# A change to a kernel

A Trainium2 kernel in raw Bass. Each change is traced through the code before it is run; then its result is given, and at the end why.

## The reference

~~~python
import numpy as np
import jax
import jax.numpy as jnp
def _softmax(x, axis=-1):
    return jax.nn.softmax(x, axis=axis)
def _gelu(x):
    return jax.nn.gelu(x, approximate=True)
def _silu(x):
    return jax.nn.silu(x)
def _sigmoid(x):
    return jax.nn.sigmoid(x)
def _layernorm(x, axis=-1, eps=1e-05):
    m = jnp.mean(x, axis=axis, keepdims=True)
    v = jnp.var(x, axis=axis, keepdims=True)
    return (x - m) / jnp.sqrt(v + eps)
def _scatter_add(tgt, idx, src, axis=0):
    return tgt.at[idx].add(src)
def _segment_sum(src, seg, n):
    return jax.ops.segment_sum(src, seg, n)
kernel_name = 'mk_sandwich_d1_jaxref_r4_d23767'
def setup_inputs(seed: int=0):
    np.random.seed(seed)
    _w = jnp.asarray
    def _L0_attn_setup():
        import jax, jax.numpy as jnp
        import numpy as np
        def log_g(x):
            return jnp.where(x >= 0, jnp.log(jax.nn.relu(x) + 0.5), -jax.nn.softplus(-x))
        key = jax.random.key(seed)
        k1, k2, k3 = jax.random.split(key, 3)
        B, S, D = (4, 1024, 512)
        D_INNER = int(D * 1.5)
        x = jax.random.normal(k1, (B, S, D), dtype=jnp.float32)
        w_hg = jax.random.normal(k2, (D, 2 * D_INNER), dtype=jnp.float32) * D ** (-0.5)
        w_out = jax.random.normal(k3, (D_INNER, D), dtype=jnp.float32) * D_INNER ** (-0.5)
        return {'x': x, 'w_hg': w_hg, 'w_out': w_out}
    _L0_attn_in = _L0_attn_setup()
    def _L0_ffn_setup():
        import jax, jax.numpy as jnp
        import numpy as np
        NUM_EXPERTS = 8
        TOP_K = 2
        EMB = 512
        MLP = 1024
        B, S = (4, 256)
        key = jax.random.key(seed)
        ks = jax.random.split(key, 5)
        scale_x = 1.0
        return {'x': jax.random.normal(ks[0], (B, S, EMB), dtype=jnp.float32), 'gate_kernel': jax.random.normal(ks[1], (EMB, NUM_EXPERTS), dtype=jnp.float32) / np.sqrt(EMB), 'w0_kernel': jax.random.normal(ks[2], (NUM_EXPERTS, EMB, MLP), dtype=jnp.float32) / np.sqrt(EMB), 'w1_kernel': jax.random.normal(ks[3], (NUM_EXPERTS, EMB, MLP), dtype=jnp.float32) / np.sqrt(EMB), 'wo_kernel': jax.random.normal(ks[4], (NUM_EXPERTS, MLP, EMB), dtype=jnp.float32) / np.sqrt(MLP)}
    _L0_ffn_in = _L0_ffn_setup()
    _d = {'L0_attn_x': _L0_attn_in['x'], 'L0_attn_w_hg': _L0_attn_in['w_hg'], 'L0_attn_w_out': _L0_attn_in['w_out'], 'L0_ffn_gate_kernel': _L0_ffn_in['gate_kernel'], 'L0_ffn_w0_kernel': _L0_ffn_in['w0_kernel'], 'L0_ffn_w1_kernel': _L0_ffn_in['w1_kernel'], 'L0_ffn_wo_kernel': _L0_ffn_in['wo_kernel']}
    _x0 = _d['L0_attn_x']
    _d['L0_attn_x'] = jax.random.normal(jax.random.fold_in(jax.random.key(seed), 1), (2, 1024, 512), dtype=_x0.dtype)
    del _x0
    return _d
def reference(L0_attn_x, L0_attn_w_hg, L0_attn_w_out, L0_ffn_gate_kernel, L0_ffn_w0_kernel, L0_ffn_w1_kernel, L0_ffn_wo_kernel):
    def _L0_attn_ref(x, w_hg, w_out):
        import jax, jax.numpy as jnp
        import numpy as np
        def log_g(x):
            return jnp.where(x >= 0, jnp.log(jax.nn.relu(x) + 0.5), -jax.nn.softplus(-x))
        hg = jnp.einsum('bsd,de->bse', x, w_hg)
        hidden, gate = jnp.split(hg, 2, axis=-1)
        log_coeffs = -jax.nn.softplus(gate)
        log_z = -jax.nn.softplus(-gate)
        log_values = log_z + log_g(hidden)
        a_star = jnp.cumsum(log_coeffs, axis=1)
        log_h = a_star + jax.lax.cumlogsumexp(log_values - a_star, axis=1)
        h = jnp.exp(log_h)
        out = jnp.einsum('bse,ed->bsd', h, w_out)
        return out
    def _L0_ffn_ref(x, gate_kernel, w0_kernel, w1_kernel, wo_kernel):
        import jax, jax.numpy as jnp
        import numpy as np
        NUM_EXPERTS = 8
        TOP_K = 2
        EMB = 512
        MLP = 1024
        B, S = (4, 256)
        gate_logits = jnp.einsum('bsd,de->bse', x, gate_kernel)
        top_k_weights, top_k_indices = jax.lax.top_k(gate_logits, TOP_K)
        top_k_weights = jax.nn.softmax(top_k_weights.astype(jnp.float32), axis=-1).astype(x.dtype)
        one_hot = jax.nn.one_hot(top_k_indices, NUM_EXPERTS, dtype=x.dtype)
        combine = jnp.einsum('bsk,bske->bse', top_k_weights, one_hot)
        h0 = jnp.einsum('bsd,edm->bsem', x, w0_kernel)
        h1 = jnp.einsum('bsd,edm->bsem', x, w1_kernel)
        inter = jax.nn.silu(h0) * h1
        out = jnp.einsum('bse,bsem,emd->bsd', combine, inter, wo_kernel)
        return out
    x = L0_attn_x
    x = x + _layernorm(_L0_attn_ref(_layernorm(x, axis=-1), L0_attn_w_hg, L0_attn_w_out), axis=-1)
    x = x + _layernorm(_L0_ffn_ref(_layernorm(x, axis=-1), L0_ffn_gate_kernel, L0_ffn_w0_kernel, L0_ffn_w1_kernel, L0_ffn_wo_kernel), axis=-1)
    return x
_drawn_inputs = setup_inputs
def setup_inputs(seed=0):
    import zlib
    import numpy as np
    out = dict(_drawn_inputs(seed))
    spreads = {}
    factors = {}
    for name, (base, spread) in spreads.items():
        noise = np.random.default_rng([zlib.crc32(name.encode()), seed]).standard_normal(out[name].shape)
        drawn = base * np.exp(spread * noise) if base else spread * noise
        out[name] = jnp.asarray(drawn.astype(out[name].dtype))
    for name, factor in factors.items():
        out[name] = (out[name] * factor).astype(out[name].dtype)
    return out
~~~

## The kernel

This version passes the check below. Parts that the changes do not touch are left out, as marked.

~~~python
from contextlib import ExitStack
import concourse.bass as bass
from concourse import mybir
F32 = mybir.dt.float32
F32R = mybir.dt.float32r
BF16 = mybir.dt.bfloat16
F16 = mybir.dt.float16
I32 = mybir.dt.int32
U32 = mybir.dt.uint32
ALU = mybir.AluOpType
ACT = mybir.ActivationFunctionType
AX = mybir.AxisListType
D = 512
DI = 768
NT = 16
# ... lines 16 to 25 stand in the diff
        self.sem = sems
        self.q = {k: [] for k in ("pe", "act", "dve", "pool", "sp")}
# ... lines 28 to 30 left out
    def wait(self, eng, *tokens):
# ... lines 32 to 39 left out
    def raw(self, eng, fn):
# ... lines 41 to 45 left out
    def do(self, eng, fn, *tokens, sem=None, by=1):
        self.wait(eng, *tokens)
        name = sem or eng
        self.q[eng].append(lambda e, s=self.sem[name]: fn(e).then_inc(s, by))
        return self.count(eng, name, by)
    def dma(self, eng, fn, sem, *tokens):
        return self.do(eng, fn, *tokens, sem=sem, by=16)
    def only_if(self, flag, ready, body):
        for eng in self.q:
            self.wait(eng, ready)
        at = {k: len(v) for k, v in self.q.items()}
        seen = {k: dict(v) for k, v in self.seen.items()}
        before = dict(self.n)
        outer, self.raised = self.raised, {k: {} for k in self.q}
        body()
        for eng, ops in self.q.items():
# ... lines 62 to 65 left out
            def run(e, eng=eng, inner=inner, raised=dict(self.raised[eng])):
# ... lines 67 to 70 left out
                with e.Else():
                    for name, by in raised.items():
                        if before.get(name, 0):
                            e.wait_ge(self.sem[name], before[name])
                        if eng == "pool" and name != "pool":
                            e.inc_swdge_sem([self.sem[name]], [by], mode="add")
# ... lines 77 to 81 left out
def build(nc, x_in, whg_in, wout_in, gate_in, w0_in, w1_in, wo_in, out):
    ctx = ExitStack()
    with ctx:
        def sb(name, shape, dt=F32):
            return ctx.enter_context(nc.sbuf_tensor(name, shape, dt))
        FR = sb("FR", [128, 28672], F32R)
        X = sb("X", [128, NT, D])
# ... lines 89 to 96 stand in the diff
        pidx = sb("pidx", [128, 1])
        upper = sb("upper", [128, 128], BF16)
        onesb = sb("onesb", [128, 128], BF16)
        onesf = sb("onesf", [128, 8])
        half = sb("half", [128, 1])
# ... lines 102 to 108 stand in the diff
        EM = sb("EM", [128, E])
        gate = sb("gate", [128, 4, E])
        mx = sb("mx", [128, NT, 8])
        mi = sb("mi", [128, NT, 8], U32)
        st = sb("st", [128, 4, 6])
        mv = sb("mv", [128, NT, 2])
        ve = sb("ve", [128, NT])
        rs = sb("rs", [128, NT])
# ... lines 117 to 122 left out
        cum = sb("cum", [128, NG + 1, E], BF16)
# ... lines 124 to 128 left out
        hotB = sb("hotB", [128, 8, 128], F16)
        hotA = sb("hotA", [128, 8, 2, 128], F16)
        acch = hotA[:, 0:2, :, :].rearrange("p n s c -> p (n s c)")[:, 0:384]
        cnt = sb("cnt", [128, 2, E], I32)
        cc = sb("cc", [128, E])
# ... lines 134 to 146 stand in the diff
        names += [f"st{i}" for i in range(4)] + [f"raw{q}" for q in range(NQ)]
        names += ["sc0", "sc1"] + [f"y{i}" for i in range(NT)] + [f"o{i}" for i in range(4)]
        P = Program({n: ctx.enter_context(nc.semaphore("s_" + n)) for n in names})
# ... lines 150 to 156 left out
        xn, yb = at(RM, 9216, 2, 512), at(RM, 10240, 4, 512)
        RW = at(RM, 0, 3, 2048)
        WHL = FR[:, 0:24576].rearrange("p (q s k n) -> p q s k n", q=NQ, s=2, k=4)
        bTh, bTl = at(FR, 24576, 2, 512), at(FR, 25600, 2, 512)
        iTh, iTl = at(FR, 26624, 2, 512), at(FR, 27648, 2, 512)
        xg, si = at(RM, 6144, 3, 512), at(RM, 7680, 2, 512)
        it, yo = at(RM, 8704, 2, 512), at(RM, 9728, 2, 512)
# ... lines 164 to 170 left out
        def load_k(c):
            dst = RW[:, c, :].rearrange("p (k h n) -> p k h n", k=4, h=2)
# ... lines 173 to 183 left out
        for g in range(1, NG):
            tok = P.dma("sp", lambda e, g=g: e.dma_start(X[:, 4 * g:4 * g + 4, :], xv[:, 4 * g:4 * g + 4, :]),
# ... lines 186 to 189 left out
        def iota(dst, pattern, base=0, mult=0):
            return P.do("pool", lambda e: e.iota(dst, pattern=pattern, base=base, channel_multiplier=mult,
                                                 allow_small_or_imprecise_dtypes=True))
        t_half = P.do("pool", lambda e: e.memset(half[:], -0.5))
# ... lines 194 to 199 left out
        t_cd = P.do("dve", lambda e: e.memset(cum[:, 0, :], 0.0))
        def more_constants():
            iota(ioth[:], [[1, 128]])
# ... lines 203 to 209 stand in the diff
            k = P.do("dve", lambda e: e.tensor_scalar(pprod[:, 0, :], cell8[:], 0.0, None, ALU.is_ge), t_cst)
            k = P.do("dve", lambda e: e.scalar_tensor_tensor(out=EM[:], in0=cell8[:], scalar=16.0,
                                                             in1=pprod[:, 0, :], op0=ALU.is_lt, op1=ALU.mult), k)
            k = P.do("dve", lambda e: e.tensor_tensor(pprod[:, 1, :], EM[:], cell8[:], ALU.mult), k)
            return P.do("dve", lambda e: e.reduce_sum(wbc[:], pprod[:, 1, :], axis=AX.X), k)
        def stats(t, src, *toks):
            k = P.do("dve", lambda e: e.bn_stats(st[:, t % 4, :], src), *toks)
            k = P.do("dve", lambda e: e.bn_aggr(mv[:, t, :], st[:, t % 4, :]), k)
# ... lines 218 to 223 stand in the diff
        Tn = [0]
        T_free = [None, None]
        def t_bank():
            i = Tn[0] % 2
            Tn[0] += 1
# ... lines 229 to 236 stand in the diff
                return m
            return i, P.do("pe", fn, free, t_id, *toks)
        def split_t(i, t_pe, dst_h, dst_l, *toks):
            src = B[i][:].rearrange("p (k n) -> p k n", k=4)
            k = P.do("act", lambda e: e.activation(dst_h, src, ACT.Copy), t_pe, *toks)
            k = P.do("dve", lambda e: e.tensor_tensor(dst_l, src, f32(dst_h), ALU.subtract), t_pe, k, *toks)
            T_free[i] = k
            return k
# ... lines 245 to 248 left out
        t_pow, t_xn, t_xT = {}, {}, {}
        t_xnfree = [None, None]
# ... lines 251 to 253 left out
        def ln1_norm(t):
            t_xn[t] = norm(t, xn[:, t % 2, :], X[:, t, :], t_pow[t], t_xnfree[t % 2])
        t_xtpe = {}
        def xt_pe(t):
            t_xtpe[t] = transpose4(xn[:, t % 2, :], t_xn[t])
            t_xnfree[t % 2] = t_xtpe[t][1]
        def xt_split(t):
            i, k = t_xtpe[t]
            c0 = 128 * (t % 4)
            t_xT[t] = split_t(i, k, xTh[:, :, c0:c0 + 128], xTl[:, :, c0:c0 + 128], t_xTfree)
# ... lines 264 to 289 left out
        t_a, t_z, t_sg, t_mx, t_zv, t_sc, t_hl, t_HG = {}, {}, {}, {}, {}, {}, {}, {}
        t_outfree = None
        t_carry = {}
        def hg(g, e_, fill1, fill2):
            n = 6 * g + e_
            i = n % 2
            G, H = B[2 + i], B[4 + i]
# ... lines 297 to 299 left out
                def fn(e, bank=bank, c0=c0):
                    for k in range(4):
                        m = three(e, bank[:], whg_h[:, k, c0:c0 + 128], whg_l[:, k, c0:c0 + 128],
                                  xTh[:, k, :], xTl[:, k, :], k == 0, k == 3)
                    return m
# ... lines 305 to 332 left out
        def out_mm(t, es):
            g, c0, bank = t // 4, 128 * (t % 4), B[6 + t % 2]
            def fn(e):
                for j in es:
                    m = three(e, bank[:], hh[:, j, c0:c0 + 128], hl[:, j, c0:c0 + 128],
                              wou_h[:, j, :], wou_l[:, j, :], j == 0, j == NE - 1)
                return m
            return P.do("pe", fn, t_woutl, O_free[t % 2], t_hl[6 * g + es[-1]])
        t_yb, t_st, t_l2, t_l2c, t_mi, t_res = {}, {}, {}, {}, {}, {}
        t_yfree = [[], [], [], []]
        def o_copy(t, t_pe):
            t_yb[t] = P.do("act", lambda e: e.activation(yb[:, t % 4, :], B[6 + t % 2][:], ACT.Copy),
                           t_pe, *t_yfree[t % 4])
            O_free[t % 2] = t_yb[t]
        def lno_stats(t):
            t_pow[t] = stats(t, yb[:, t % 4, :], t_yb[t])
        def lno_apply(t):
            y = yb[:, t % 4, :]
            k = norm(t, y, y, t_pow[t])
            t_res[t] = P.do("dve" if t >= NT - 4 else "pool", lambda e: e.tensor_tensor(X[:, t, :], X[:, t, :], y, ALU.add), k)
        def ln2_stats(t):
            t_pow[t] = stats(t, X[:, t, :], t_res[t])
# ... lines 355 to 367 stand in the diff
            def fn(e):
                for k in range(4):
                    m = e.matmul(B[i][:, 0:E], src[:, 128 * k:128 * k + 128], gate[:, k, :],
                                 start=(k == 0), stop=(k == 3))
# ... lines 372 to 380 stand in the diff
        t_W, t_hot, t_acc, t_tabp = {}, {}, {}, {}
        def r_mask(g):
            sl = slice(4 * g, 4 * g + 4)
# ... lines 384 to 390 left out
        def r_prefix(g):
            i, free = t_bank()
            W = B[i][:, 0:4 * E].rearrange("p (j e) -> p j e", e=E)
            def fn(e):
                e.matmul(W, onesb[:], cum[:, g:g + 1, :].to_broadcast([128, 4, E]), start=True, stop=False)
                e.matmul(W, upper[:], Mt[:], start=False, stop=False)
                for s in range(1, 4):
# ... lines 398 to 411 stand in the diff
            yield
            k = P.do("dve", lambda e: e.reduce_sum(code[:].rearrange("p (j k) -> p j k", k=2), prod[:], axis=AX.X), k)
            yield
# ... lines 415 to 420 left out
        def r_hot(g, n):
            t, k = 4 * g + n // 2, t_cod[g]
            ka = P.do("dve", lambda e: e.tensor_scalar(hotA[:, n, 1, :], ioth[:], codf[:, 1, n:n + 1], None,
                                                  ALU.is_equal), k, t_hotfree[0])
            kb = P.do("dve", lambda e: e.tensor_scalar(hotB[:, n, :], ioth[:], codf[:, 0, n:n + 1], None,
                                                      ALU.is_equal), k, t_hotfree[0])
# ... lines 427 to 439 stand in the diff
            t_hotfree[0] = k
            t_tabp[g] = (i, k)
        def r_sum(g):
            i, k = t_tabp[g]
# ... lines 444 to 460 stand in the diff
            t_wh0[q] = P.do("act", lambda e: e.activation(WHL[:, q, 0, :, :], src, ACT.Copy),
                            raw_tok(q, 0), free, sem="wh")
        def lo0(q, free, parts=(0, 1)):
            src = RW[:, q % 3, :].rearrange("p (k n) -> p k n", k=4)
            dh, dl = WHL[:, q, 0, :, :], WHL[:, q, 1, :, :]
            toks = raw_tok(q, 0), free, t_wh0[q]
# ... lines 467 to 472 left out
            by = 1 + len(POOLQ) if q == 5 else 1
            t_wl0[q] = P.do("dve", lambda e: e.tensor_tensor(dl, src, f32(dh), ALU.subtract), *toks, sem="wl", by=by)
# ... lines 475 to 481 stand in the diff
                with e.If(regs["act"][0] == 1):
                    e.wait_ge(S[raw[0]], raw[1])
                    e.wait_ge(S[free[0]], free[1])
                    e.activation(dh, src, ACT.Copy).then_inc(S["wh"], 1)
                with e.Else():
                    e.wait_ge(S["wh"], n)
                    e.sem_inc(S["wh"], 1)
            def dve(e):
                with e.If(regs["dve"][0] == 1):
                    e.wait_ge(S["wh"], n + 1)
                    e.tensor_tensor(dl, src, f32(dh), ALU.subtract).then_inc(S["wl"], 1)
                with e.Else():
                    e.wait_ge(S["wl"], n)
                    e.sem_inc(S["wl"], 1)
# ... lines 496 to 499 left out
        def load_flags(b):
            for eng in ("act", "dve"):
                P.raw(eng, lambda e, eng=eng: regs[eng].__setitem__(
                    0, e.value_load(meta[0:1, 1, b:b + 1], min_val=0, max_val=1)))
        def put(e, which, q):
            e.dma_start(RW[:, q % 3, :].rearrange("p (k n) -> p k n", k=4),
                        piece(w0_in, w1_in, wo_in, which, q)).then_inc(P.sem[f"raw{q}"], 16)
        def load0(q, *toks):
            P.wait("sp", *toks)
            P.raw("sp", lambda e: put(e, 0, q))
            P.count("sp", f"raw{q}", 16)
        def loads(b):
            S = P.sem
            def fn(e):
                ex = e.value_load(meta[0:1, 0, b:b + 1], min_val=0, max_val=7)
                new = e.value_load(meta[0:1, 1, b:b + 1], min_val=0, max_val=1)
# ... lines 516 to 529 stand in the diff
                P.count("sp", f"raw{q}", 16)
        def later(f, *a):
            return lambda: f(*a)
        def wout_split(i):
            nonlocal t_woutl
            src = RM[:, 1024 * i:1024 * i + 1024].rearrange("p (k n) -> p k n", k=2)
# ... lines 536 to 550 left out
        for g in range(NG):
            one = [[] for _ in range(NE)]
# ... lines 553 to 561 left out
            else:
                t0 = 4 * (g - 1)
# ... lines 564 to 577 left out
            if g < NG - 1:
# ... lines 579 to 582 left out
                one[5] += [L(ln1_norm, t1 + 1)]
            for e_ in range(NE):
                hg(g, e_, one[e_], two[e_])
# ... lines 586 to 672 stand in the diff
                                                      ALU.logical_shift_right), k)
            yield
            k = P.do("dve", lambda e: e.tensor_scalar_max(pair[:, 1, :], cnt[:, 1, :], 1.0), k)
            yield
            kc = P.do("dve", lambda e: e.tensor_tensor_scan(cc[:], onesf[:], pair[:, 1, :], 0.0, ALU.mult, ALU.add),
# ... lines 678 to 686 left out
            k = P.do("dve", lambda e: e.tensor_scalar(pc[:, 2:3], wbc[:], pc[:, 1:2], 1000.0, ALU.is_ge, ALU.mult), k)
            yield
            k = P.do("dve", lambda e: e.scalar_tensor_tensor(out=pc[:, 3:4], in0=pc[:, 0:1], scalar=wbc[:, 0:1],
# ... lines 690 to 743 stand in the diff
                    m = three(e, bank[:], xh, xl, WHL[:, q, 0, k, :], WHL[:, q, 1, k, :], k == 0, k == 3)
                return m
            t_H[b, q] = t_rel[b, q] = P.do("pe", fn, t_xs[b], wl_tok(b, q), free)
        def silu(b, j):
            t_si[b, j] = P.do("act", lambda e: e.activation(si[:, j, :], B[2 + j][:], ACT.Silu),
                              t_H[b, 2 * j], t_in.get((b - 1, j)), t_hl[23])
        def inter(b, j):
            t_in[b, j] = P.do("dve", lambda e: e.tensor_tensor(it[:, j, :], B[4 + j][:], si[:, j, :], ALU.mult),
                              t_si[b, j], t_H[b, 2 * j + 1], t_wo.get((b - 1, j, "t")))
        def i_t(b, j):
# ... lines 754 to 760 stand in the diff
                    m = three(e, B[6 + b % 2][:], iTh[:, j, 128 * k:128 * k + 128], iTl[:, j, 128 * k:128 * k + 128],
                              WHL[:, 4 + j, 0, k, :], WHL[:, 4 + j, 1, k, :], j == 0 and k == 0, j == 1 and k == 3)
                return m
            t_wo[b, j] = t_rel[b, 4 + j] = P.do("pe", fn, t_wo[b, j, "s"], wl_tok(b, 4 + j),
                                                t_yo.get(b - 2, t_yb[15]) if j == 0 else None)
        def y_out(b):
            t_yo[b] = P.do("act", lambda e: e.activation(yo[:, b % 2, :], B[6 + b % 2][:], ACT.Copy),
# ... lines 768 to 833 stand in the diff
                P.only_if(meta[0:1, 3, b:b + 1], t_meta, lambda: block_step(b))
        Y = RM[:].rearrange("p (c k d) -> p c k d", c=12, k=2)
# ... lines 836 to 838 left out
        for q in range(NQ):
            P.wait("sp", (f"raw{q}", P.n[f"raw{q}"]))
# ... lines 841 to 869 left out
        for c in range(4):
            P.wait("sp", t_fin[12 + c])
# ... lines 872 to 917 left out
~~~

## The check

Each version is built for the chip and then run in the instruction-level simulator with its race detector on. The run must end, and the outputs must be finite and agree with the reference within bounds. A version can fail by a data race, a semaphore race, a deadlock, NaN or inf, wrong values, a read of memory that it has not written, or a refusal by the build. The simulator fills memory that was never written with NaN and refuses most reads of bytes that still belong to an earlier tile.

## Change 1, to the kernel above

~~~diff
--- before.py
+++ after.py
@@ -16,10 +16,12 @@
 NG = 4
 NE = 6
 E = 8
-NB = 39
+KE = 2
+NB = 39 + KE
+NBW = NB + 1
 NQ = 6
 EPS = 1e-5
-POOLQ = (1, 2)
+POOLQ = (0, 1, 3)
 SLOT0 = 2 * 2048
 class Program:
     def __init__(self, sems):
@@ -89,8 +91,8 @@
         RM = sb("RM", [128, 12288])
         xgt = sb("xgt", [128, 512])
         acc = sb("acc", [128, 384])
-        cmp = xgt[0:1, 0:320].rearrange("p (b e) -> p b e", e=E)
-        emap = xgt[0:1, 320:480].rearrange("p (s b) -> p s b", s=4)
+        cmp = xgt[0:1, 0:8 * NBW].rearrange("p (b e) -> p b e", e=E)
+        emap = xgt[0:1, 8 * NBW:12 * NBW].rearrange("p (s b) -> p s b", s=4)
         iotaf = acc[:, 0:128]
         ident = sb("ident", [128, 128])
         ioth = sb("ioth", [128, 128], F16)
@@ -102,7 +104,7 @@
         tokid = sb("tokid", [128, NT])
         ie8 = sb("ie8", [128, E])
         e2048 = sb("e2048", [128, E])
-        ib = sb("ib", [128, 40])
+        ib = sb("ib", [128, NBW])
         slotc = sb("slotc", [128, NB])
         cell8 = sb("cell8", [128, E])
         wbc = sb("wbc", [128, 1])
@@ -134,13 +136,15 @@
         pair = sb("pair", [128, 2, E])
         pprod = sb("pprod", [128, 2, E])
         pc = sb("pc", [128, 4])
-        sel = sb("sel", [128, 40], F16)
-        u1 = sb("u1", [128, 2, NB])
-        meta = sb("meta", [1, 4, 40], I32)
+        sel = sb("sel", [128, NBW], F16)
+        u1 = sb("u1", [128, NB])
+        meta = sb("meta", [1, 4, NBW], I32)
+        padc = sb("padc", [128, E])
         gidx = sb("gidx", [128, NB], U32)
         sidx = sb("sidx", [128, NB], U32)
         B = [ctx.enter_context(nc.psum_tensor(f"B{i}", [128, 512], F32)) for i in range(8)]
         xn2 = nc.dram_tensor("xn2_scratch", (2048, D), F32).ap()
+        xn2a = nc.dram_tensor("xn2a_scratch", (1536, D), F32).ap()
         ys = nc.dram_tensor("ys_scratch", (SLOT0 + NB * 128, D), F32).ap()
         names = ["pe", "act", "dve", "pool", "wh", "wl", "g0", "g1", "g2", "gate"]
         names += [f"x{i}" for i in range(7)] + [f"k{i}" for i in range(3)] + ["wout"]
@@ -203,7 +207,7 @@
             iota(tokid[:], [[128, NT]], 0, 1)
             iota(ie8[:], [[1, E]])
             iota(e2048[:], [[2048, E]])
-            iota(ib[:], [[1, 40]])
+            iota(ib[:], [[1, NBW]])
             iota(slotc[:], [[128, NB]], SLOT0, 1)
             return iota(cell8[:], [[-16, E]], 0, 1)
         def cell_constants():
@@ -218,6 +222,17 @@
             k = P.do("dve", lambda e: e.tensor_scalar_add(ve[:, t:t + 1], mv[:, t, 1:2], EPS), k)
             return P.do("pool", lambda e: e.tensor_tensor(rs[:, t:t + 1], ve[:, t:t + 1], half[:], ALU.pow),
                         k, t_half)
+        def stats2(a, b):
+            def one(t, src, tok):
+                k = P.do("dve", lambda e: e.bn_stats(st[:, t % 4, :], src), tok)
+                yield
+                k = P.do("dve", lambda e: e.bn_aggr(mv[:, t, :], st[:, t % 4, :]), k)
+                yield
+                k = P.do("dve", lambda e: e.tensor_scalar_add(ve[:, t:t + 1], mv[:, t, 1:2], EPS), k)
+                t_pow[t] = P.do("pool", lambda e: e.tensor_tensor(rs[:, t:t + 1], ve[:, t:t + 1], half[:], ALU.pow),
+                                k, t_half)
+            for _ in zip(one(*a), one(*b)):
+                pass
         def norm(t, dst, src, *toks):
             return P.do("dve", lambda e: e.tensor_scalar(dst, src, mv[:, t, 0:1], rs[:, t:t + 1],
                                                          ALU.subtract, ALU.mult), *toks)
@@ -229,8 +244,8 @@
             free, T_free[i] = T_free[i], False
             assert free is not False
             return i, free
-        def transpose4(src, *toks, bank=(None, None)):
-            i, free = bank if bank[0] else t_bank()
+        def transpose4(src, *toks):
+            i, free = t_bank()
             def fn(e):
                 for k in range(4):
                     m = e.transpose(B[i][:, 128 * k:128 * k + 128], src[:, 128 * k:128 * k + 128], ident[:])
@@ -355,13 +370,15 @@
         def ln2_apply(t):
             y = yb[:, t % 4, :]
             t_yb[t] = norm(t, y, X[:, t, :], t_pow[t])
-            t_st[t] = P.dma("sp", lambda e: e.dma_start(xn2[128 * t:128 * t + 128, :], y), f"st{t % 4}", t_yb[t])
+            for dst in (xn2, xn2a) if t < 12 else (xn2,):
+                t_st[t] = P.dma("sp", lambda e, dst=dst: e.dma_start(dst[128 * t:128 * t + 128, :], y),
+                                f"st{t % 4}", t_yb[t])
         def l2t(t):
-            i, k = transpose4(yb[:, t % 4, :], t_yb[t], bank=(t - 10 if 12 <= t < 15 else None, t_mx.get(23)))
+            i, k = transpose4(yb[:, t % 4, :], t_yb[t])
             t_yfree[t % 4] = [k, t_st[t]]
-            dst = xn[:, t % 2, :] if t >= 12 else xgt[:]
+            dst = xn[:, 1, :] if t in (13, 15) else xgt[:]
             c = P.do("act", lambda e: e.activation(dst, B[i][:], ACT.Copy), k,
-                     t_l2.get(t - 1 if t < 12 else t - 2), t_xnfree[t % 2])
+                     t_l2.get(t - 1 if t < 12 else t - 2), t_xnfree[1] if t == 13 else None)
             t_l2c[t] = (i, c, dst)
         def gate_mm(t):
             i, c, src = t_l2c[t]
@@ -372,9 +389,7 @@
                 return m
             t_l2[t] = k = P.do("pe", fn, c, t_gate)
             k = P.do("dve", lambda e: e.max(mx[:, t, :], B[i][:, 0:E]), k)
-            t_mi[t] = P.do("dve", lambda e: e.max_index(mi[:, t, :], mx[:, t, :], B[i][:, 0:E]), k)
-            if i < 2:
-                T_free[i] = t_mi[t]
+            t_mi[t] = T_free[i] = P.do("dve", lambda e: e.max_index(mi[:, t, :], mx[:, t, :], B[i][:, 0:E]), k)
         t_cum = {0: t_cd}
         t_M = {}
         t_hotfree = [None]
@@ -398,14 +413,15 @@
                     m = e.matmul(W[:, s:4, :], onesb[:], Mt[:, 0:4 - s, :], start=False, stop=(s == 3))
                 return m
             t_W[g] = (i, P.do("pe", fn, t_cum[g], t_M[g], free))
-        t_cod = {}
+        t_cod, t_Wc = {}, {}
+        t_pad = None
         def r_codes(g):
             i, k0 = t_W[g]
             t_W[g] = k0
             W = B[i][:, 0:4 * E].rearrange("p (j e) -> p j e", e=E)
             k = P.do("dve", lambda e: e.tensor_tensor(Wc[:], W, e2048[:].unsqueeze(1).to_broadcast([128, 4, E]),
-                                                      ALU.add), k0)
-            T_free[i] = k
+                                                      ALU.add), k0, t_pad if g == 3 else None)
+            T_free[i] = t_Wc[g] = k
             yield
             k = P.do("dve", lambda e: e.tensor_tensor(prod[:], oh[:], Wc[:].unsqueeze(2).to_broadcast([128, 4, 2, E]),
                                                       ALU.mult), k)
@@ -427,13 +443,11 @@
             t_hot[g, n] = kb, P.do("act", lambda e: e.activation(hotA[:, n, 0, :], hotA[:, n, 1, :], ACT.Copy,
                                                              scale=tokid[:, t:t + 1]), ka, t_hotfree[0])
         def r_table(g):
-            i, free = t_bank() if g < NG - 2 else (5, t_mx[23] if g == NG - 2 else None)
-            first, last = g < NG - 1, g != NG - 2
+            i, free = t_bank()
             def part(e, n):
-                m = e.matmul(B[i][:, 0:256], hotB[:, n, :], hotA[:, n, :, :], start=(first and n == 0), stop=False)
+                m = e.matmul(B[i][:, 0:256], hotB[:, n, :], hotA[:, n, :, :], start=(n == 0), stop=False)
                 if n % 2:
-                    m = e.matmul(B[i][:, 256:384], hotB[:, n, :], hotA[:, n, 1, :], start=False,
-                                 stop=(last and n == 7))
+                    m = e.matmul(B[i][:, 256:384], hotB[:, n, :], hotA[:, n, 1, :], start=False, stop=(n == 7))
                 return m
             for n in range(8):
                 k = P.do("pe", lambda e, n=n: part(e, n), *t_hot[g, n], free if n == 0 else None)
@@ -444,17 +458,18 @@
             if g == 0:
                 k = P.do("dve", lambda e: e.tensor_copy(acc[:], B[i][:, 0:384]), k, t_cd)
             elif g == NG - 1:
-                k = P.do("dve", lambda e: e.tensor_tensor(acch, acc[:], B[i][:, 0:384], ALU.add), k, t_acc[g - 2])
+                k = P.do("dve", lambda e: e.tensor_tensor(acch, acc[:], B[i][:, 0:384], ALU.add), k, t_acc[g - 1])
             else:
                 k = P.do("dve", lambda e: e.tensor_tensor(acc[:], acc[:], B[i][:, 0:384], ALU.add), k, t_acc[g - 1])
             t_acc[g] = k
-            if g < NG - 2:
-                T_free[i] = k
+            T_free[i] = k
         t_wl0 = {}
         regs = {"act": [None], "dve": [None]}
         t_rel = {}
+        def turn(b):
+            return max(b - KE + 1, 0)
         def raw_tok(q, b):
-            return (f"raw{q}", 16 * (b + 1))
+            return (f"raw{q}", 16 * (turn(b) + 1))
         t_wh0 = {}
         def hi0(q, free):
             src = RW[:, q % 3, :].rearrange("p (k n) -> p k n", k=4)
@@ -475,7 +490,7 @@
         def split_piece(b, q):
             src = RW[:, q % 3, :].rearrange("p (k n) -> p k n", k=4)
             dh, dl = WHL[:, q, 0, :, :], WHL[:, q, 1, :, :]
-            n = NQ * b + q
+            n = NQ * turn(b) + q
             free, raw = t_rel[b - 1, q], raw_tok(q, b)
             S = P.sem
             def act(e):
@@ -516,14 +531,14 @@
                 nxt = e.value_load(meta[0:1, 2, b:b + 1], min_val=0, max_val=7)
                 with e.If(new == 1):
                     for q in range(3, 6):
-                        e.wait_ge(S["wl"], NQ * b + q - 2)
+                        e.wait_ge(S["wl"], NQ * turn(b) + q - 2)
                         put(e, ex, q)
                     for q in range(3):
-                        e.wait_ge(S["wl"], NQ * b + q + 4)
+                        e.wait_ge(S["wl"], NQ * turn(b) + q + 4)
                         put(e, nxt, q)
                 with e.Else():
                     for q in (3, 4, 5, 0, 1, 2):
-                        e.wait_ge(S[f"raw{q}"], 16 * (b + (1 if q < 3 else 0)))
+                        e.wait_ge(S[f"raw{q}"], 16 * (turn(b) + (1 if q < 3 else 0)))
                         e.sem_inc(S[f"raw{q}"], 16)
             P.raw("sp", fn)
             for q in range(NQ):
@@ -586,87 +601,69 @@
             t_xTfree = t_HG[6 * g + 5]
             t0 = 4 * g
             last = g == NG - 1
+            if last:
+                break
             out_mm(t0, [0, 1, 2, 3, 4])
             if g:
                 gate_mm(t0 - 1)
-            if not last:
-                xt_pe(t0 + 4)
-                xt_pe(t0 + 5)
+            xt_pe(t0 + 4)
+            xt_pe(t0 + 5)
             out_mm(t0 + 1, [0, 1, 2, 3, 4])
-            if not last:
-                xt_split(t0 + 4)
-                xt_split(t0 + 5)
-                ln1_norm(t0 + 6)
-                ln1_norm(t0 + 7)
+            xt_split(t0 + 4)
+            xt_split(t0 + 5)
+            ln1_norm(t0 + 6)
+            ln1_norm(t0 + 7)
             if g:
                 r_mask(g - 1)
-            if last:
-                for q in range(3):
-                    hi0(q, t_HG[23])
-                lo0(0, t_HG[23])
-                lo0(1, t_HG[23], [0])
-                load0(3, t_wl0[0])
             o_copy(t0, out_mm(t0, [5]))
             o_copy(t0 + 1, out_mm(t0 + 1, [5]))
-            if not last:
-                xt_pe(t0 + 6)
-                xt_split(t0 + 6)
-                o_copy(t0 + 2, out_mm(t0 + 2, list(range(NE))))
-                xt_pe(t0 + 7)
-                xt_split(t0 + 7)
-                if g:
-                    r_prefix(g - 1)
-                    for _ in r_codes(g - 1):
-                        pass
-                    for n in range(8):
-                        r_hot(g - 1, n)
-                t_outfree = out_mm(t0 + 3, list(range(NE)))
-                o_copy(t0 + 3, t_outfree)
-        r_prefix(2)
-        lno_stats(12)
-        lno_stats(13)
-        lo0(1, t_HG[23], [1])
-        load0(4, t_wl0[1])
-        o_copy(14, out_mm(14, list(range(NE))))
-        lno_apply(12)
-        lno_apply(13)
-        ln2_stats(12)
-        ln2_stats(13)
-        ln2_apply(12)
-        ln2_apply(13)
-        lno_stats(14)
-        out_mm(15, [0, 1, 2])
-        l2t(12)
-        l2t(13)
-        for _ in r_codes(2):
-            pass
-        lno_apply(14)
-        ln2_stats(14)
-        t_outfree = out_mm(15, [3, 4, 5])
-        o_copy(15, t_outfree)
-        r_hot(2, 0)
-        r_hot(2, 1)
-        ln2_apply(14)
-        lno_stats(15)
-        gate_mm(12)
-        lno_apply(15)
-        gate_mm(13)
-        ln2_stats(15)
-        lo0(2, t_HG[23])
-        load0(5, t_wl0[2])
-        l2t(14)
-        ln2_apply(15)
-        gate_mm(14)
-        l2t(15)
-        for n in range(2, 8):
-            r_hot(2, n)
-        gate_mm(15)
-        hi0(3, t_outfree)
-        r_mask(3)
-        t_A = (t_outfree, t_hl[23])
+            xt_pe(t0 + 6)
+            xt_split(t0 + 6)
+            o_copy(t0 + 2, out_mm(t0 + 2, list(range(NE))))
+            xt_pe(t0 + 7)
+            xt_split(t0 + 7)
+            if g:
+                r_prefix(g - 1)
+                for _ in r_codes(g - 1):
+                    pass
+                for n in range(8):
+                    r_hot(g - 1, n)
+            t_outfree = out_mm(t0 + 3, list(range(NE)))
+            o_copy(t0 + 3, t_outfree)
+        def rows_of(tabs, n, b0, toks):
+            bs = slice(b0, b0 + n)
+            tg = P.do("dve", lambda e: e.tensor_copy(gidx[:, bs], tabs[:, 0, :]), toks)
+            k = P.do("dve", lambda e: e.scalar_tensor_tensor(out=u1[:, bs], in0=tabs[:, 1, :], scalar=1.0,
+                                                             in1=slotc[:, bs], op0=ALU.subtract, op1=ALU.mult), toks)
+            k = P.do("dve", lambda e: e.tensor_tensor(u1[:, bs], tabs[:, 0, :], u1[:, bs], ALU.subtract), k)
+            return tg, P.do("dve", lambda e: e.scalar_tensor_tensor(out=sidx[:, bs], in0=tabs[:, 2, :], scalar=2048.0,
+                                                                    in1=u1[:, bs], op0=ALU.mult, op1=ALU.add), k)
+        def early_rows():
+            i, free = t_bank()
+            tabs = B[i][:, 0:3 * KE].rearrange("p (s n) -> p s n", n=KE)
+            def fn(e):
+                for s in range(3):
+                    m = e.matmul(tabs[:, s, :], acc[:, 128 * s:128 * s + 128], ident[:, 0:KE], start=True, stop=True)
+                return m
+            r = rows_of(tabs, KE, 0, P.do("pe", fn, t_acc[2], free))
+            T_free[i] = r[1]
+            return r
+        def early_counts():
+            i, free = t_bank()
+            n3 = B[i][:, 0:1]
+            k = P.do("pe", lambda e: e.matmul(n3, onesb[:], cum[:, 3, 0:1], start=True, stop=True), t_cum[3], free)
+            k0 = P.do("dve", lambda e: e.memset(padc[:], 127.0))
+            T_free[i] = P.do("dve", lambda e: e.tensor_scalar(e2048[:, 0:1], n3, -1.0, 128.0 * KE, ALU.mult, ALU.add),
+                             k, t_Wc[2])
+            k = P.do("dve", lambda e: e.tensor_scalar_max(e2048[:, 0:1], e2048[:, 0:1], 0.0), T_free[i])
+            return P.do("dve", lambda e: e.tensor_scalar_add(padc[:, 0:1], e2048[:, 0:1], 127.0), k, k0)
+        kc = t_sel = None
         def blocks():
             nonlocal kc, t_sel
-            k = P.do("dve", lambda e: e.tensor_scalar_add(cnt[:, 0, :], Nps, 127.0), kn)
+            ni, free = t_bank()
+            Nps = B[ni][:, 0:E]
+            kn = P.do("pe", lambda e: e.matmul(Nps, onesb[:], cum[:, NG, :], start=True, stop=True), t_cum[NG], free)
+            k = P.do("dve", lambda e: e.tensor_tensor(cnt[:, 0, :], Nps, padc[:], ALU.add), kn, t_pad)
             T_free[ni] = k
             yield
             k = P.do("dve", lambda e: e.tensor_scalar(cnt[:, 1, :], cnt[:, 0, :], 7, None,
@@ -690,54 +687,48 @@
                                                              in1=pc[:, 2:3], op0=ALU.add, op1=ALU.add), k)
             yield
             t_sel = P.do("dve", lambda e: e.tensor_scalar(sel[:], ib[:], pc[:, 3:4], None, ALU.is_equal), k)
-        kc = t_sel = None
-        ni, free = t_bank()
-        Nps = B[ni][:, 0:E]
-        kn = P.do("pe", lambda e: e.matmul(Nps, onesb[:], cum[:, NG, :], start=True, stop=True), t_cum[NG], free)
-        r_prefix(3)
-        r_table(2)
-        hi0(4, t_outfree)
-        steps = blocks()
-        for _ in r_codes(3):
-            next(steps)
-        for n in range(8):
-            r_hot(3, n)
-            next(steps, None)
-        for _ in steps:
-            pass
-        r_table(3)
-        r_sum(3)
-        i, free = t_bank()
-        tabs = B[i][:, 0:120].rearrange("p (s n) -> p s n", n=40)
-        def fn(e):
-            for s in range(3):
-                m = e.matmul(tabs[:, s, :], acch[:, 128 * s:128 * s + 128], sel[:], start=True, stop=True)
-            return m
-        k = P.do("pe", fn, t_acc[3], t_sel, free)
-        t_gi = P.do("dve", lambda e: e.tensor_copy(gidx[:], tabs[:, 0, 0:NB]), k)
-        k1 = P.do("dve", lambda e: e.scalar_tensor_tensor(out=u1[:, 0, :], in0=tabs[:, 1, 0:NB], scalar=1.0,
-                                                          in1=slotc[:], op0=ALU.subtract, op1=ALU.mult), k)
-        k1 = P.do("dve", lambda e: e.tensor_tensor(u1[:, 0, :], tabs[:, 0, 0:NB], u1[:, 0, :], ALU.subtract), k1)
-        t_sidx = P.do("dve", lambda e: e.scalar_tensor_tensor(out=sidx[:], in0=tabs[:, 2, 0:NB], scalar=2048.0,
-                                                              in1=u1[:, 0, :], op0=ALU.mult, op1=ALU.add), k1)
-        T_free[i] = t_sidx
+        def late_rows():
+            i, free = t_bank()
+            n = NB - KE
+            tabs = B[i][:, 0:3 * n].rearrange("p (s n) -> p s n", n=n)
+            def fn(e):
+                for s in range(3):
+                    m = e.matmul(tabs[:, s, :], acch[:, 128 * s:128 * s + 128], sel[:, KE:NB], start=True, stop=True)
+                return m
+            r = rows_of(tabs, n, KE, P.do("pe", fn, t_acc[3], t_sel, free))
+            T_free[i] = r[1]
+            return r
+        def block_map():
+            k = P.do("dve", lambda e: e.tensor_tensor(cmp, ib[0:1, :].unsqueeze(2).to_broadcast([1, NBW, E]),
+                                                      cc[0:1, :].unsqueeze(1).to_broadcast([1, NBW, E]), ALU.is_ge),
+                     kc, t_l2[14])
+            k = P.do("dve", lambda e: e.reduce_sum(emap[:, 0, :], cmp, axis=AX.X), k)
+            P.do("dve", lambda e: e.tensor_scalar(emap[:, 3, :], emap[:, 0, :], 7.5, None, ALU.is_lt), k)
+            k = P.do("dve", lambda e: e.tensor_scalar_min(emap[:, 0, :], emap[:, 0, :], 7.0), k)
+            P.do("dve", lambda e: e.tensor_tensor(emap[:, 1, 1:NBW], emap[:, 0, 1:NBW], emap[:, 0, 0:NBW - 1],
+                                                  ALU.subtract), k)
+            P.do("dve", lambda e: e.tensor_scalar(emap[:, 2, :], emap[:, 0, :], 1.0, 7.0, ALU.add, ALU.min), k)
+            k = P.do("dve", lambda e: e.memset(emap[:, 1, 0:1], 1.0))
+            return P.do("dve", lambda e: e.tensor_copy(meta[:], emap), k)
         t_g, t_XT, t_xs = {}, {}, {}
         t_H, t_si, t_in, t_yo = {}, {}, {}, {}
         t_wo, t_sct = {}, {}
+        t_rows = {}
         def wl_tok(b, q):
-            return ("wl", NQ * b + q + 1) if b else t_wl0[q]
+            return ("wl", NQ * turn(b) + q + 1) if b >= KE else t_wl0[q]
         def gather(b):
-            P.wait("pool", t_gi, t_sc[23], t_hl[23], *[t_st[t] for t in range(12, 16)], t_XT.get(b - 3))
+            P.wait("pool", t_rows[b >= KE][0], t_sc[23], t_hl[23], t_XT.get(b - 3),
+                   *[t_st[t] for t in range(8, 16 if b >= KE else 12)])
             t_g[b] = P.dma("pool", lambda e: e.indirect_dma_start(
-                out=xg[:, b % 3, :], out_offset=None, in_=xn2,
+                out=xg[:, b % 3, :], out_offset=None, in_=xn2 if b >= KE else xn2a,
                 in_offset=bass.IndirectOffsetOnAxis(ap=gidx[:, b:b + 1], axis=0)), f"g{b % 3}")
         def x_t(b):
             i, t_XT[b] = transpose4(xg[:, b % 3, :], t_g[b])
             v = lambda r: r[:, b % 2, :].rearrange("p (k n) -> p k n", k=4)
-            t_xs[b] = split_t(i, t_XT[b], v(bTh), v(bTl), t_A[0], t_A[1], t_H.get((b - 2, 3)))
+            t_xs[b] = split_t(i, t_XT[b], v(bTh), v(bTl), t_outfree, t_hl[23], t_H.get((b - 2, 3)))
         def h_mm(b, q):
             bank = B[(2, 4, 3, 5)[q]]
-            free = t_in.get((b - 1, q // 2)) if b else (t_mi[12], t_mi[14], t_mi[13], t_acc[3])[q]
+            free = t_in.get((b - 1, q // 2)) if b else t_mx[23]
             def fn(e):
                 for k in range(4):
                     xh, xl = bTh[:, b % 2, 128 * k:128 * k + 128], bTl[:, b % 2, 128 * k:128 * k + 128]
@@ -754,7 +745,7 @@
             i, k = transpose4(it[:, j, :], t_in[b, j])
             t_wo[b, j, "t"] = k
             v = lambda r: r[:, j, :].rearrange("p (k n) -> p k n", k=4)
-            t_wo[b, j, "s"] = split_t(i, k, v(iTh), v(iTl), t_A[0], t_A[1], t_wo.get((b - 1, j)))
+            t_wo[b, j, "s"] = split_t(i, k, v(iTh), v(iTl), t_outfree, t_hl[23], t_wo.get((b - 1, j)))
         def wo_mm(b, j):
             def fn(e):
                 for k in range(4):
@@ -768,66 +759,168 @@
                            t_wo[b, 1], t_sct.get(b - 2), t_st[12], t_st[13], t_st[14], t_st[15])
             t_sct[b] = P.dma("pool", lambda e: e.indirect_dma_start(
                 out=ys, out_offset=bass.IndirectOffsetOnAxis(ap=sidx[:, b:b + 1], axis=0),
-                in_=yo[:, b % 2, :], in_offset=None), f"sc{b % 2}", t_yo[b], t_sidx)
-        for b in range(3):
+                in_=yo[:, b % 2, :], in_offset=None), f"sc{b % 2}", t_yo[b], t_rows[b >= KE][1])
+        def steps(b, early=False):
+            more = b + 1 < NB
+            def cut(q):
+                if more and not early:
+                    split_piece(b + 1, q)
+            if more and not early:
+                load_flags(b + 1)
+                loads(b + 1)
+                cut(0)
+            silu(b, 0)
+            h_mm(b, 1)
+            yield
+            inter(b, 0)
+            cut(1)
+            h_mm(b, 2)
+            silu(b, 1)
+            i_t(b, 0)
+            cut(2)
+            yield
+            h_mm(b, 3)
+            inter(b, 1)
+            if more and (not early or b + 1 < KE):
+                x_t(b + 1)
+            if not early and b + 3 < NB:
+                gather(b + 3)
+            cut(3)
+            yield
+            wo_mm(b, 0)
+            i_t(b, 1)
+            cut(4)
+            yield
+            if more and (not early or b + 1 < KE):
+                h_mm(b + 1, 0)
+            yield
+            wo_mm(b, 1)
+            y_out(b)
+            cut(5)
+        t_L = t_HG[23]
+        out_mm(12, [0, 1, 2, 3, 4])
+        gate_mm(11)
+        out_mm(13, [0, 1])
+        r_mask(2)
+        r_prefix(2)
+        out_mm(13, [2, 3, 4])
+        hi0(0, t_L)
+        hi0(1, t_L)
+        lo0(0, t_L)
+        load0(3, t_wl0[0])
+        for _ in r_codes(2):
+            pass
+        r_hot(2, 0)
+        r_hot(2, 1)
+        o_copy(12, out_mm(12, [5]))
+        r_hot(2, 2)
+        o_copy(13, out_mm(13, [5]))
+        for n in range(3, 8):
+            r_hot(2, n)
+        out_mm(14, [0, 1, 2])
+        lno_stats(12)
+        lno_stats(13)
+        r_table(2)
+        lo0(1, t_L, [0])
+        o_copy(14, out_mm(14, [3, 4, 5]))
+        r_sum(2)
+        t_rows[False] = early_rows()
+        for b in range(KE):
             gather(b)
+        lno_apply(12)
+        lno_apply(13)
+        out_mm(15, [0, 1, 2])
+        lo0(1, t_L, [1])
+        load0(4, t_wl0[1])
+        hi0(2, t_L)
+        stats2((12, X[:, 12, :], t_res[12]), (13, X[:, 13, :], t_res[13]))
+        t_outfree = out_mm(15, [3, 4, 5])
+        lno_stats(14)
+        o_copy(15, t_outfree)
+        x_t(0)
+        ln2_apply(12)
+        ln2_apply(13)
+        lo0(2, t_L)
+        load0(5, t_wl0[2])
+        l2t(12)
+        t_pad = early_counts()
+        h_mm(0, 0)
+        hi0(3, t_outfree)
+        lo0(3, t_outfree)
+        lno_apply(14)
+        lno_stats(15)
+        b0 = steps(0, True)
+        next(b0)
+        gate_mm(12)
+        l2t(13)
+        lno_apply(15)
+        ln2_stats(14)
+        hi0(4, t_outfree)
+        next(b0)
+        gate_mm(13)
+        ln2_stats(15)
+        ln2_apply(14)
+        ln2_apply(15)
+        lo0(4, t_outfree)
+        next(b0)
+        l2t(14)
+        l2t(15)
+        gate_mm(14)
+        gate_mm(15)
         hi0(5, t_outfree)
-        k = P.do("dve", lambda e: e.tensor_tensor(cmp, ib[0:1, :].unsqueeze(2).to_broadcast([1, 40, E]),
-                                                  cc[0:1, :].unsqueeze(1).to_broadcast([1, 40, E]), ALU.is_ge), kc, t_l2[11])
-        k = P.do("dve", lambda e: e.reduce_sum(emap[:, 0, :], cmp, axis=AX.X), k)
-        P.do("dve", lambda e: e.tensor_scalar(emap[:, 3, :], emap[:, 0, :], 7.5, None, ALU.is_lt), k)
-        k = P.do("dve", lambda e: e.tensor_scalar_min(emap[:, 0, :], emap[:, 0, :], 7.0), k)
-        P.do("dve", lambda e: e.tensor_tensor(emap[:, 1, 1:40], emap[:, 0, 1:40], emap[:, 0, 0:39], ALU.subtract), k)
-        P.do("dve", lambda e: e.tensor_scalar(emap[:, 2, :], emap[:, 0, :], 1.0, 7.0, ALU.add, ALU.min), k)
-        k = P.do("dve", lambda e: e.memset(emap[:, 1, 0:1], 1.0))
-        t_meta = P.do("dve", lambda e: e.tensor_copy(meta[:], emap), k)
-        lo0(3, t_outfree)
-        x_t(0)
-        lo0(4, t_outfree)
+        r_mask(3)
+        next(b0)
         lo0(5, t_outfree)
+        bl = blocks()
+        next(bl)
+        r_prefix(3)
+        for _ in r_codes(3):
+            next(bl)
+        for _ in bl:
+            pass
+        next(b0)
+        t_meta = block_map()
+        for n in range(4):
+            r_hot(3, n)
+        for _ in b0:
+            pass
+        b1 = steps(1, True)
+        next(b1)
+        for n in range(4, 8):
+            r_hot(3, n)
+        next(b1)
+        r_table(3)
+        r_sum(3)
+        t_rows[True] = late_rows()
+        for b in range(KE, 5):
+            gather(b)
         for q in range(3):
             P.wait("sp", t_wl0[q + 3])
             P.raw("sp", lambda e, q=q: put(e, 1, q))
             P.count("sp", f"raw{q}", 16)
-        h_mm(0, 0)
         for eng in ("act", "dve", "sp"):
             P.wait(eng, t_meta)
+        next(b1)
+        next(b1)
+        load_flags(2)
+        loads(2)
+        x_t(2)
+        split_piece(2, 0)
+        split_piece(2, 1)
+        split_piece(2, 2)
+        split_piece(2, 3)
+        h_mm(2, 0)
+        for _ in b1:
+            pass
+        split_piece(2, 4)
+        split_piece(2, 5)
         k = P.do("dve", lambda e: e.tensor_tensor(lgap[:], mx[:, :, 0], mx[:, :, 1], ALU.subtract), t_mi[15])
         P.do("act", lambda e: e.activation(w01[:, 0, :], lgap[:], ACT.Sigmoid), k)
         t_w01 = P.do("act", lambda e: e.activation(w01[:, 1, :], lgap[:], ACT.Sigmoid, scale=-1.0), k)
         def block_step(b):
-            more = b + 1 < NB
-            if more:
-                load_flags(b + 1)
-                loads(b + 1)
-                split_piece(b + 1, 0)
-            silu(b, 0)
-            h_mm(b, 1)
-            inter(b, 0)
-            if more:
-                split_piece(b + 1, 1)
-            h_mm(b, 2)
-            silu(b, 1)
-            i_t(b, 0)
-            if more:
-                split_piece(b + 1, 2)
-            h_mm(b, 3)
-            inter(b, 1)
-            if more:
-                x_t(b + 1)
-                if b + 3 < NB:
-                    gather(b + 3)
-                split_piece(b + 1, 3)
-            wo_mm(b, 0)
-            i_t(b, 1)
-            if more:
-                split_piece(b + 1, 4)
-                h_mm(b + 1, 0)
-            wo_mm(b, 1)
-            y_out(b)
-            if more:
-                split_piece(b + 1, 5)
-        for b in range(NB):
+            for _ in steps(b):
+                pass
+        for b in range(KE, NB):
             if b < 32:
                 block_step(b)
             else:
~~~

### Trace

1. Hunks in order.
   - Constants: `KE=2`, `NB=41`, `NBW=42`, `POOLQ=(0,1,3)`.
   - `cmp`/`emap` are resized inside `xgt`; `ib`, `sel`, `meta` are widened; `u1` becomes `[128, NB]`; `padc` and DRAM `xn2a` are new.
   - `stats2` is a new interleaved statistics helper touching `st`, `mv`, `ve`, `rs` and `t_pow`.
   - `transpose4`, `l2t` and `gate_mm` use B0/B1 only. `ln2_apply` stores twice for t<12.
   - `r_codes`, `r_table` and `r_sum` lose their special banks.
   - `turn(b)` rescales the `raw` and `wl` counts.
   - The tail is rewritten: early blocks 0 and 1, `early_rows`, `early_counts`, `late_rows`, `block_map`, the `steps` generator.

2. Space and views. `cmp` takes 8*42=336 columns and `emap` 336..504, a width of 168=4*42, inside `xgt`'s 512. `u1` shrinks by 148 bytes per partition and the additions are about 100 bytes.

3. Does expert 0 really own blocks 0 and 1 before group 3 is routed? `early_counts` sets `e2048[:,0]` to max(256-n3, 0) after `t_Wc[2]`, and `r_codes(3)` waits `t_pad`. Group 3's tokens of expert 0 therefore start at code 256 or later. `padc` adds the same pad to the block count, giving at least two blocks. The largest total is floor((4096+256+8*127)/128)=41=NB.

4. Early indices. `early_rows` multiplies `acc` (F32) by `ident[:,0:2]` (F32), which picks cells 0 and 1. An empty slot gives token 0 and row `slotc`. `gather(0)` reads `xn2a`, which only tiles 0..11 write. It waits `t_st[8..11]`, the running totals of st0..st3 with both stores counted, and tile 12's store follows `o_copy(12)`, which waited for `t_yfree[0]`. Ordered.

5. Counts. At b=2, `turn`=1: `split_piece(2,q)` has n=6+q and `raw_tok` is 32. `raw0..2` held 16 and receive `put(e,1,q)`, which makes 32. For q of 3..5, `loads(2)` raises 16 to 32. For the initial `wl`, DVE pieces 2, 4 and 5 add 1+1+(1+3)=6=NQ. The body by which `lo0` hands pieces to pool is left out. The last trip, b=40, has `turn`=39 and n=234+q, consistent with one loads/split turn per block after b=1.

6. Banks B0/B1: could `assert free is not False` fire? `early_counts` takes the bank opposite `l2t(12)`; `gate_mm(12)` releases that one; `l2t(13)` holds it while `i_t(0,0)` takes the other; `gate_mm(13)` releases; `x_t(1)` takes and frees one. `l2t(14)` and `l2t(15)` hold both, and `gate_mm(14)`, `gate_mm(15)` release both before the next `t_bank`. It does not fire.

7. Does `xgt` or `xn[:,1,:]` get overwritten early? `l2t(12)` waits only for `t_l2[10]` by name, but its transpose follows `gate_mm(11)` on PE. The Trainium skill's TensorE page says matmuls complete in program order, so waiting on the transpose covers the earlier read. `yo[:,0]` is RM 9728..10240, the same bytes as `xn[:,1]`; `y_out(0)` waits `t_wo[0,1]`, queued after `gate_mm(15)`. `block_map` waits `t_l2[14]` before writing `cmp`.

8. Now `stats2((12,...),(13,...))`. Each `one` has two `yield`s and a third segment holding `tensor_scalar_add(ve...)` and `t_pow[t] = P.do("pool", ... ALU.pow)`. The driver is `for _ in zip(one(*a), one(*b)): pass`.
   - Trip 1: a issues `bn_stats(12)` and yields; b issues `bn_stats(13)` and yields.
   - Trip 2: a issues `bn_aggr(12)`; b issues `bn_aggr(13)`.
   - Trip 3: zip advances a. It issues `ve[12]` and `rs[12]`, sets `t_pow[12]`, and returns.

9. Is b advanced in trip 3? `zip` stops at the first exhausted iterator, and a comes first, so `next(b)` is not called. The `ve[13]` and `rs[13]` instructions for the second layernorm are never emitted. `t_pow[13]` keeps its value from `lno_stats(13)`, so there is no missing key.

10. Does another call refill `rs[13]`? The tail has `ln2_stats(14)` and `ln2_stats(15)`, and the old `ln2_stats(12)`, `ln2_stats(13)` are removed. Nothing between `stats2` and `ln2_apply(13)` writes `rs[:,13:14]`. So `ln2_apply(13)` runs `norm(13, y, X[:,13,:], t_pow[13])` with the new mean from `mv[13]` and the old `rs[13]`, the inverse deviation of the attention output.

11. Size of the error. X after the first residual has variance near 2, so the right factor is about 0.71. The attention output is a projection, scaled by `D_INNER ** (-0.5)`, of running averages with mean square somewhat below 1, so the stale factor is near 1.1. Tile 13's rows are scaled by roughly 1.5. The scaled rows pass to `gate_mm(13)` and, through `xn2`, to the experts. `Sigmoid` of the logit gap and `Silu` are nonlinear, so the final layernorm does not cancel the factor. 128 of 2048 rows come out wrong.

12. Would a race or NaN appear from it first? `rs[13]` was written, so no NaN. `mv[13]` by `bn_aggr(13)` is read later on DVE under a stale token. The skill's VectorE page warns that a same-engine read after a write needs a wait. However, `lno_stats(14)`, issued in between, has `bn_aggr(14)` wait on the DVE count of `bn_stats(14)`, above that of `bn_aggr(13)`, which orders it.

13. Remaining places. `x_t(0)` waits `t_outfree`, set by then. `h_mm(0,q)` waits `t_mx[23]`, the token the old code used for B2..B5. `wo_mm(0,0)` finds `t_yb[15]` replaced by the norm token, which follows `o_copy(15)`. `split_piece(2,4)` and `split_piece(2,5)` come after `wo_mm(1,0)` and `wo_mm(1,1)`. The raw waits in `loads(2)` are fed by later ACT/DVE splits that do not need a later sp op. Final output lines are left out.

14. Weighing. The dropped third segment happens on every schedule and leaves finite, wrongly scaled rows in tile 13; no printed line shows a race, hang or refusal before it. The forecast is wrong values, with some doubt only about how tight the bound is.

Verdict before the run: it gives wrong values (chance of passing: 4 in 100).

### Result

The version gave wrong values.

~~~text
output 0 (2, 1024, 512): relative error 2.263e-02 (under 2e-2 is asked for); farthest at (1, 679, 21): -0.5499309301376343 for -1.273435115814209
~~~

## Trying a fix

Steps 8 to 10 found this. In the message's (1, 679, 21), row 679 of batch 1 is token 1024 + 679 = 1703, or 13*128 + 39, inside tile 13, whose `rs[:, 13:14]` stays stale. A last `yield` in `one` lets `zip` advance the second generator through its third segment.

~~~diff
--- before.py
+++ after.py
@@ -232,4 +232,5 @@
                 t_pow[t] = P.do("pool", lambda e: e.tensor_tensor(rs[:, t:t + 1], ve[:, t:t + 1], half[:], ALU.pow),
                                 k, t_half)
+                yield
             for _ in zip(one(*a), one(*b)):
                 pass
~~~

Trip 3 now issues `ve` and `rs` for tile 12 and then for tile 13; only trip 4 ends `zip`, when nothing is left to issue. `t_pow[13]` becomes the new pool token, so `norm` waits for the right factor. Two instructions are added and no space. The other generators are drained by plain loops. The remaining risk is a smaller value error that tile 13 hid. Chance of passing: 93 in 100.

The patched version passed the check.

The run confirms that the missing third segment of the second generator was what put the output out of bounds; the patched version was not run on a chip. The `yield` cures the fault and gives up nothing: the interleaving stays, and the only waits added are those that the two restored instructions need and that of `ln2_apply(13)` for the new `rs[:, 13:14]`. It still relies on both generators having equally many `yield`s. The driver line `for _ in zip(one(*a), one(*b)):` is the other place to mend.

## Why change 1 failed

The deciding rule is Python's own: `zip` stops at its first exhausted argument and does not resume the later ones, so with equally many `yield`s in each, what stands after the last `yield` of the later ones is lost. Before the change, `ln2_stats(12)` and `ln2_stats(13)` were plain calls of `stats` that ran to their end. A chip would be harmed too, since the built program lacks the instructions (not run).

The trace in hindsight. Steps 8 to 10 decided it: the trip-by-trip run of `zip` and the search for another writer of `rs[:,13:14]`. Step 13 is false in "The raw waits in `loads(2)` are fed by later ACT/DVE splits": those splits feed the `wl` waits of the `new == 1` branch, while the `raw` waits stand in the `Else` and are met by DMAs put earlier on sp. Step 11's factors are estimates; the result confirms tile 13 and the failure, not the factor 1.5. Step 1 is false in saying that `r_codes` loses a special bank: it had none, and it gains the `t_pad` wait and the `t_Wc` record, while only `r_table` and `r_sum` drop the special banks. Step 5 leaves part of `lo0` unseen, and step 13 the final output. The pass of the patched version, with one `yield` added, shows that the early-block scheme, its banks and its counts meet the check.

To carry over. When straight-line helper calls are turned into interleaved Python generators, check that the driver resumes every generator past its last `yield`, and list which instructions stand after that `yield`; a stale token and a stale buffer of the same name can hide the loss.
